# A change to a kernel

A Trainium2 kernel in raw Bass. Each change is traced through the code before it is run; then its result is given, and at the end why.

## The inputs

From the reference program:

~~~python
kernel_name = 'mk_gnn_resnorm_d1_gnn_r8_697fc6'
~~~

The reference program's inputs, by name, type and shape:

~~~text
x: float32 [6250, 256]
src: int32 [100000]
dst: int32 [100000]
L0_gnn_Wq: float32 [256, 256]
L0_gnn_bq: float32 [256]
L0_gnn_Wk: float32 [256, 256]
L0_gnn_bk: float32 [256]
L0_gnn_Wv: float32 [256, 256]
L0_gnn_bv: float32 [256]
L0_gnn_Wp: float32 [256, 256]
L0_gnn_bp: float32 [256]
L0_gnn_ln_g: float32 [256]
L0_gnn_ln_b: float32 [256]
L0_gnn_W1: float32 [1024, 256]
L0_gnn_b1: float32 [1024]
L0_gnn_W2: float32 [256, 1024]
L0_gnn_b2: float32 [256]
~~~

## The kernel

This version passes the check below. Parts that the changes do not touch are left out, as marked.

~~~python
import concourse.bass as bass
from concourse import mybir
from contextlib import ExitStack
P = 128
C, H = 256, 8
HD = C // H
HIDDEN = 4 * C
KC = C // P
FC = HIDDEN // P
ACC = C + H
TILES = 4
SLOTS = 8
HALF_TURN = SLOTS // 2
HALF = 16
WIN = 32
WINDOW_STARTS = (0, 10, 25, 41)
PAIR_TILES = 2 * TILES
# ... lines 18 to 26 left out
SB = 2 * P
X_SLOTS = 5
ST_SLOTS = 4
# ... lines 30 to 47 stand in the diff
    Q_UNITS = EARLY_Q + TURNS - 1
    Q_CHECKED = (PAIRS - 2) // 4
    ROWS = UNITS * SB
    KV_HALVES = sum(kv_halves(u) for u in range(UNITS))
    SUPERBLOCKS = -(-nodes // SB)
    FIRST_ROWS = nodes - (SUPERBLOCKS - 1) * SB
    WINDOWS = -(-nodes // P)
    CHECKED = PAIRS // 4
# ... lines 56 to 63 stand in the diff
    kv_dram = nc.dram_tensor("kv_rows", [KV_HALVES * P, 2 * C], f32).ap()
    q_dram = nc.dram_tensor("q_rows", [Q_UNITS * SB, C], f32).ap()
    agg_dram = nc.dram_tensor("agg_rows", [ROWS, ACC], f32).ap()
    ctx, early = ExitStack(), ExitStack()
    with ctx:
        def sb(name, shape, dt=f32, stack=ctx):
            return stack.enter_context(nc.sbuf_tensor(name, shape, dt))
        def sem(name):
            return ctx.enter_context(nc.semaphore(name))
        iota_row = sb("iota_row", [P, P])
        iota_col = sb("iota_col", [P, 1])
# ... lines 75 to 109 stand in the diff
        onehotT = sb("onehotT", [P, 4, 2 * P])
# ... lines 111 to 117 stand in the diff
        acc_sb = sb("acc_sb", [P, 4, ACC])
        agg_in = sb("agg_in", [P, 2, ACC])
# ... lines 120 to 127 left out
        hT = sb("hT", [P, KC, SB])
# ... lines 129 to 133 left out
        root = sb("root", [P, 4, 6])
        window_base = sb("window_base", [P, 1])
# ... lines 136 to 142 stand in the diff
        xT_parts = sb("xT_parts", [P, 2, 2, KC, SB], f32r, early)
        kv_out = sb("kv_out", [P, ST_SLOTS, 2, 2 * C], f32, early)
# ... lines 145 to 150 stand in the diff
        bank6 = ctx.enter_context(nc.psum_tensor("bank6", [P, 512], f32))
        bank7 = ctx.enter_context(nc.psum_tensor("bank7", [P, 512], f32))
        s_const = sem("constants_ready")
        s_ident = sem("ident_cleared")
        s_placer = sem("place_rows_ready")
# ... lines 156 to 162 stand in the diff
        s_w2 = sem("ffn2_weights_in")
        s_whi = sem("qkv_weights_hi")
        s_wlo = sem("qkv_weights_lo")
        s_bias = sem("bias_parts")
        s_lo = sem("bias_lo_row_in")
# ... lines 168 to 171 left out
        s_mm = sem("kv_projected")
# ... lines 173 to 185 left out
        s_tstart = sem("tile_starts_ready")
        s_start = sem("window_starts_ready")
# ... lines 188 to 193 stand in the diff
        s_qe = sem("q_rows_ready")
        s_prod = sem("prod_ready")
# ... lines 196 to 198 left out
        s_ev = sem("weighted_ready")
# ... lines 200 to 223 left out
        f_ev = sem("ffn1_biased")
# ... lines 225 to 254 left out
        s_gate_sp = sem("gate_sp")
        block = ctx.enter_context(nc.Block())
        def weight_part(t):
            return (slice(t, t + 1), slice(C, 3 * C)) if t < KC else (slice(0, KC), slice(0, C))
# ... lines 259 to 273 stand in the diff
                return TILES
            return sum((n // 2 * PAIR_TILES + 2 * t + n % 2) * P < EDGES for t in range(TILES))
        def pairs_needed(s):
            return min(4 * s + 3, PAIRS) if isinstance(s, int) else 4 * s + 3
        def general_tiles(eng, window_start=None, group_start=None, tile=None, window_end=None):
            with eng.Fori(0, WINDOWS) as w:
# ... lines 280 to 292 left out
        def on_general(eng, path):
            eng.wait_ge(s_flag, 1)
# ... lines 295 to 297 left out
        def gather_rows(rows, index):
            return nc.gpsimd.indirect_dma_start(
                out=rows, out_offset=None, in_=kv_dram,
                in_offset=bass.IndirectOffsetOnAxis(ap=index, axis=0))
# ... lines 302 to 309 left out
        def wv_transposes(bank=bank6):
            for a in range(2):
                for k in range(KC):
                    last = nc.tensor.transpose(bank[:, (a * KC + k) * P:(a * KC + k + 1) * P],
# ... lines 314 to 317 left out
        def bias_matmul(rows, col):
            cols = slice(col, col + rows.shape[1])
            nc.tensor.matmul(rows, one_rows[:], bias_rows[:, cols], start=True, stop=False)
        def out_projection():
            bias_matmul(bank6[:], 0)
            for a in range(2):
                for k in range(KC):
                    last = nc.tensor.matmul(bank6[:, a * C:(a + 1) * C],
# ... lines 326 to 332 left out
        def h_transposes():
            for k in range(KC):
                for a in range(2):
                    last = nc.tensor.transpose(bank7[:, k * SB + a * P:k * SB + (a + 1) * P],
                                               hn[:, a, k * P:(k + 1) * P], ident[:])
            return last
        def scale_hT():
            for k in range(KC):
                last = nc.scalar.activation(hT[:, k], bank7[:, k * SB:(k + 1) * SB], ACT.Identity,
                                            scale=lngb_sb[:, k, 0:1], bias=lngb_sb[:, k, 1:2])
            return last
        def ffn1_pair(pair, bank=bank7):
            for j in range(2):
                f = 2 * pair + j
                for k in range(KC):
                    last = nc.tensor.matmul(bank[:, j * SB:(j + 1) * SB],
# ... lines 349 to 351 left out
        def bias_pair(pair, bank=bank7):
            for j in range(2):
                f = 2 * pair + j
                last = nc.scalar.activation(hid[:, f], bank[:, j * SB:(j + 1) * SB], ACT.Identity,
# ... lines 356 to 359 left out
        def ffn2_part(fs, bank=bank6):
            if fs[0] == 0:
                bias_matmul(bank[:], 2 * C)
            for f in fs:
                for a in range(2):
                    last = nc.tensor.matmul(bank[:, a * C:(a + 1) * C], hid[:, f, a * P:(a + 1) * P],
# ... lines 366 to 370 left out
        def moments(tiles, step):
            rows = [(i, x2[:, i] if i < 2 else z[:, i - 2]) for i in range(tiles.start, tiles.stop)]
            step(*[nc.vector.bn_stats(stats[:, i], v) for i, v in rows])
            nc.vector.sem_inc(s_gate_dve, 1)
# ... lines 375 to 386 left out
        def scale_rows(to, rows, first, tiles=range(2)):
            for a in tiles:
                last = nc.scalar.activation(to[:, a], rows[:, a], ACT.Identity, scale=root[:, first + a, 0:1],
                                            bias=root[:, first + a, 5:6])
            return last
        def norm_rows(to, rows, first):
            for a in range(2):
                last = nc.vector.tensor_scalar(to[:, a], rows[:, a], mv[:, first + a, 0:1],
# ... lines 395 to 411 left out
        def _(sp):
# ... lines 413 to 421 left out
            def load_destination_rows(turn, t):
                cols = bass.ds(turn * (SLOTS * P) + t * (HALF_TURN * P), HALF_TURN * P)
                sp.dma_start(dst_rows[:, t], edge_dstT[:, cols]).then_inc(s_drow[t], 16)
# ... lines 425 to 427 left out
            load_weight(KC)
            sp.dma_start(bkv_sb[:], b_kv.broadcast_to([P, 2 * C])).then_inc(s_bq, 16)
            sp.dma_start(bq_sb[:], b_q.broadcast_to([P, C])).then_inc(s_bq, 16)
            for u in range(1, min(X_SLOTS, UNITS)):
# ... lines 432 to 437 stand in the diff
                load_destination_rows(0, t)
            for u in range(UNITS):
# ... lines 440 to 443 left out
                if u < EARLY_Q:
                    sp.wait_ge(s_qb, u + 1)
                    sp.dma_start(q_dram[u * SB:(u + 1) * SB, :].rearrange("(a p) n -> p a n", p=P), q_out[:, u])\
# ... lines 447 to 455 stand in the diff
            sp.wait_ge(s_qst, 16 * EARLY_Q)
            def pair_base(p):
                sp.sem_inc(s_gate_sp, 1)
                return sp.value_load(bases_sb[0:1, bass.ds(p, 1)], min_val=0, max_val=NODES - 1)
            def load_q_windows(p, slot):
# ... lines 461 to 463 left out
                for i in range(TILES):
                    sp.dma_start(qwin[WIN * i:WIN * (i + 1), slot], q_dram[bass.ds(base + WINDOW_STARTS[i], WIN), :])\
                        .then_inc(s_qwin[slot], 16)
            def load_next_rows(turn, t):
                sp.wait_ge(s_ohT, 4 * turn + 2 * t + 2)
                sp.sem_inc(s_gate_sp, 1)
# ... lines 470 to 476 stand in the diff
                    .then_inc(s_src[buffer], 16)
            def load_q_unit(turn):
                if exists(turn - 1, Q_UNITS - EARLY_Q):
                    sp.wait_ge(f_qm, turn)
                    sp.sem_inc(s_gate_sp, 1)
                sp.dma_start(xq_sb[:], xT[:, bass.ds((turn + EARLY_Q) * SB, SB)].rearrange("(k p) n -> p k n", p=P))\
                    .then_inc(f_xq, 16)
            def store_q_unit(turn):
                sp.wait_ge(f_qb, turn + 1)
                sp.sem_inc(s_gate_sp, 1)
                sp.dma_start(q_dram[bass.ds((turn + EARLY_Q) * SB, SB), :].rearrange("(a p) n -> p a n", p=P), q_next[:])\
                    .then_inc(f_qst, 16)
            def store_sums(p, slot):
                base = pair_base(p)
                sp.wait_ge(s_accc, p + 1)
                if exists(p - 1, PAIRS):
                    sp.sem_inc(s_gate_sp, 1)
                    sp.wait_ge(s_aggst, 16 * p)
                sp.sem_inc(s_gate_sp, 1)
# ... lines 496 to 504 stand in the diff
                if (turn, i) in ((0, 7), (1, 1)):
                    k = turn
                    sp.dma_start(w1_sb[:, k * HIDDEN:(k + 1) * HIDDEN], w1T[k * P:(k + 1) * P, :]).then_inc(s_w1, 16)
                if (turn, i) in ((1, 3), (1, 5)):
                    fs = slice((i // 4) * FC // 2 * P, (i // 4 + 1) * FC // 2 * P)
                    sp.dma_start(w2_sb[:, (i // 4) * FC // 2 * C:(i // 4 + 1) * FC // 2 * C]
                                 .rearrange("p (k n) -> p k n", k=FC // 2),
                                 w2T[fs, :].rearrange("(k p) n -> p k n", p=P)).then_inc(s_w2, 16)
            def load_node_sums(s):
                sp.wait_ge(s_aggst, 16 * pairs_needed(s))
                if exists(s - 1, SUPERBLOCKS):
                    sp.sem_inc(s_gate_sp, 1)
                    sp.wait_ge(f_wv, s)
                sp.sem_inc(s_gate_sp, 1)
                load_sums(s).then_inc(f_agg, 16)
            def load_node_x(s):
                if exists(s - 1, SUPERBLOCKS):
                    sp.wait_ge(f_xx, s)
                sp.sem_inc(s_gate_sp, 1)
                load_x(s).then_inc(f_x, 16)
            def load_last_x(s):
                sp.wait_ge(f_x, 16 * s)
                sp.wait_ge(f_qst, 16 * (Q_UNITS - EARLY_Q))
                sp.sem_inc(s_gate_sp, 1)
                load_x(s, q_next).then_inc(f_x, 16)
            def store_nodes(s):
                sp.wait_ge(f_out, s + 1)
                if exists(s - 1, SUPERBLOCKS):
                    sp.sem_inc(s_gate_sp, 1)
                    sp.wait_ge(f_st, 16 * s)
                sp.sem_inc(s_gate_sp, 1)
# ... lines 536 to 571 left out
            last = SUPERBLOCKS - 1
# ... lines 573 to 575 left out
            for a in range(2):
                sp.wait_ge(f_out, SUPERBLOCKS + a)
                first = (last - 1) * SB + FIRST_ROWS + a * P
                sp.dma_start(out[first:first + P, :], y_out[:, a]).then_inc(f_st, 16)
            sp.wait_ge(f_st, 16 * (SUPERBLOCKS + 1))
            def general():
                sp.sem_inc(g_turn, 1)
                def window(w):
                    sp.wait_ge(g_turn, w * (HALVES * HALF) + 1)
                    sp.sem_inc(s_gate_sp, 1)
                    sp.dma_start(qwin[:, 0], q_dram[bass.ds(w * P, P), :]).then_inc(g_q, 16)
                def group(n, g):
                    sp.wait_ge(g_turn, n * HALF + 1)
                    sp.sem_inc(s_gate_sp, 1)
                    sp.dma_start(src_sb[:, 0], edge_src[:, bass.ds(g * HALF, HALF)]).then_inc(g_src, 16)
                    sp.dma_start(g_dst_sb[:], edge_dst[:, bass.ds(g * HALF, HALF)]).then_inc(g_dst, 16)
                def store(w):
                    sp.wait_ge(g_turn, (w + 1) * (HALVES * HALF) + 1)
                    sp.sem_inc(s_gate_sp, 1)
                    sp.dma_start(agg_dram[bass.ds(w * P, P), :], acc_sb[:, 0]).then_inc(g_st, 16)
                    sp.wait_ge(g_st, 16 * (w + 1))
                    sp.sem_inc(s_gate_sp, 1)
                general_tiles(sp, window_start=window, group_start=group, window_end=store)
                def nodes(s):
                    if exists(s - 1, SUPERBLOCKS):
                        sp.wait_ge(g_out, 16 * s)
                        sp.sem_inc(s_gate_sp, 1)
# ... lines 603 to 605 left out
                    sp.sem_inc(s_gate_sp, 1)
# ... lines 607 to 611 left out
        def _(pool):
            nc.gpsimd.memset(ident[:], 0.0).then_inc(s_ident, 1)
# ... lines 614 to 625 left out
            for i in range(TILES):
# ... lines 627 to 630 left out
            nc.gpsimd.memset(one_rows[:].bitcast(f32), 1.0).then_inc(s_const, 1)
            pool.wait_ge(s_ident, 1)
# ... lines 633 to 638 stand in the diff
            def edges(turn, r, parity):
                for i in range(SLOTS):
                    n = SLOTS * turn + i
# ... lines 642 to 644 left out
                    if i % 4 == 0:
                        pool.wait_ge(s_src[buffer], 16 * (r + 1))
# ... lines 647 to 653 stand in the diff
            def general():
                def group(n, g):
                    pool.wait_ge(g_src, 16 * (n + 1))
                def tile(m, n, i):
                    pool.wait_ge(g_turn, m + 1)
                    pool.sem_inc(s_gate_pool, 1)
                    gather_rows(kv[:, 0, 0, :], src_sb[:, 0, i:i + 1]).then_inc(g_kv[i], 16)
# ... lines 661 to 663 left out
        def _(pe):
            def split_matmul(rows, terms):
                passes = [(l[i], r[j]) for i, j in ((0, 0), (0, 1), (1, 0)) for l, r in terms]
                for n, (lhsT, rhs) in enumerate(passes):
                    last = nc.tensor.matmul(rows, lhsT, rhs, start=(n == 0), stop=(n == len(passes) - 1))
                return last
            def first_rows(rows):
# ... lines 671 to 680 left out
                for k in range(KC):
                    last = nc.tensor.matmul(rows, x_lo[k], w_hi[k], start=False, stop=(k == KC - 1))
                return last
            for u in range(UNITS):
                if u:
                    pe.wait_ge(s_xlo, u + 1)
                for a in range(kv_halves(u)):
# ... lines 688 to 690 left out
                    if n == 0:
                        first_rows(quad[:, 0, :]).then_inc(s_mm, 1)
# ... lines 693 to 696 left out
                    ) for k in range(KC)]).then_inc(s_mm, 1)
# ... lines 698 to 701 left out
                if u == 0:
                    pe.wait_ge(s_whi, KC + 1)
                    pe.wait_ge(s_wlo, KC + 1)
                for a in range(2):
                    rows = (bank4, bank5)[u % 2][:, a * C:(a + 1) * C]
                    last = split_matmul(rows, [(
# ... lines 708 to 710 left out
                last.then_inc(s_qm, 1)
# ... lines 712 to 716 left out
            def q_rows(n, slot, p, uses):
                pe.wait_ge(s_qwin[slot // 2], 64 * uses)
                pe.wait_ge(s_ohT, p + 1)
# ... lines 720 to 722 left out
                for i in range(TILES):
                    rows = slice(WIN * i, WIN * (i + 1))
                    last = nc.tensor.matmul(quad[:, i, 0:C], onehotT[rows, slot // 2, cols], qwin[rows, slot // 2],
                                            start=True, stop=True)
                last.then_inc(s_qe, 1)
            def sums(n, slot, p):
                pe.wait_ge(s_ev, n + 1)
                if slot % 2 == 0 and exists(p - 1, PAIRS):
                    pe.wait_ge(s_accc, p)
                for i in range(TILES):
                    last = nc.tensor.matmul(bank4[WIN * i:WIN * (i + 1), 0:ACC],
                                            onehot[:, slot // 2, TILES * (slot % 2) + i, :], ev[:, slot % 4, i],
                                            start=(slot % 2 == 0 and (i > 0 or not exists(p - 1, PAIRS))),
                                            stop=(slot % 2 == 1), skip_group_check=(i == 0))
                last.then_inc(s_part, 1)
            def project_q(turn):
                pe.wait_ge(f_xq, 16 * (turn + 1))
                if exists(turn - 3, SUPERBLOCKS):
                    pe.wait_ge(f_z, turn - 2)
# ... lines 742 to 749 stand in the diff
                    pe.wait_ge(f_qb, s + 2)
                if exists(s - 2, SUPERBLOCKS):
                    pe.wait_ge(f_z, s - 1)
                wv_transposes().then_inc(f_wvT, 1)
            def project_out(s):
# ... lines 755 to 767 stand in the diff
                if pair == 0 and isinstance(s, int) and s == 0:
                    pe.wait_ge(s_w1, 32)
                if pair > 0:
                    pe.wait_ge(f_ev, 4 * s + pair)
                ffn1_pair(pair).then_inc(f_f1, 1)
            def ffn2(s, part):
                if part == 0 and isinstance(s, int) and s == 0:
# ... lines 775 to 781 left out
                last = ffn2_part(F2_PARTS[part])
                if part == 2:
                    last.then_inc(f_f2, 1)
            def edges(turn, r, parity):
                for i in range(SLOTS):
# ... lines 787 to 793 left out
                    if exists(n - 2, BATCHES):
                        sums(n - 2, (i - 2) % SLOTS, 4 * turn + (i - 2) // 2)
# ... lines 796 to 800 left out
            def node_steps(turn, i):
# ... lines 802 to 807 stand in the diff
                    transpose_wv(turn - 1)
# ... lines 809 to 816 left out
            pe.wait_ge(s_kvb, KV_HALVES)
            pe.wait_ge(s_qb, EARLY_Q)
            pe.wait_ge(s_chk, 8)
# ... lines 820 to 826 stand in the diff
            pe.wait_ge(f_gelu, s - 1)
# ... lines 828 to 848 left out
            pe.wait_ge(s_ev, BATCHES)
# ... lines 850 to 859 left out
            def general():
                def tile(m, n, i):
                    pe.wait_ge(g_oh, m + 1)
                    nc.tensor.transpose(bank4[:, 0:P], g_onehot[:], ident[:]).then_inc(g_ohT, 1)
# ... lines 864 to 869 left out
                def window(w):
                    pe.wait_ge(g_q, 16 * (w + 1))
                    pe.sem_inc(s_gate_pe, 1)
# ... lines 873 to 890 left out
        def _(act):
            def x_high(u):
                act.wait_ge(s_x[u % X_SLOTS], 16 * (u // X_SLOTS + 1))
                if u >= 2:
                    act.wait_ge(s_mm, 2 * u - 2)
                    act.wait_ge(s_qm, min(u - 1, EARLY_Q))
                nc.scalar.activation(xT_parts[:, u % 2, 0], xT_sb[:, u % X_SLOTS], ACT.Copy).then_inc(s_xhi, 1)
            def weight_high(t):
                ks, cols = weight_part(t)
                act.wait_ge(s_w[t], 16)
                nc.scalar.activation(wqkv_sb[:, 0, ks, cols], wqkv_in[:, ks, cols], ACT.Copy).then_inc(s_whi, 1)
            weight_high(0)
            x_high(0)
            for t in range(1, KC + 1):
# ... lines 905 to 910 stand in the diff
                    act.wait_ge(s_ohT, p)
                nc.scalar.activation(distance[:], dst_rows[:, slot // 2, slot % 2 * 2 * P:(slot % 2 + 1) * 2 * P],
                                     ACT.Abs, bias=minus_start[:, bass.ds(p, 1)]).then_inc(s_dist, 1)
# ... lines 914 to 916 left out
                nc.scalar.activation(onehotT[:, slot], distance[:], ACT.Relu, scale=-1.0, bias=one_col[:])                    .then_inc(s_ohT, 1)
            def exponent(n, slot):
                act.wait_ge(s_clip, n + 1)
                if exists(n - 1, BATCHES):
                    act.wait_ge(s_ev, n)
                if exists(n - 4, BATCHES):
                    act.wait_ge(s_part, n - 3)
                first = EX_COL + slot % 2 * TILES * H
# ... lines 925 to 928 left out
            def stage(p, slot):
# ... lines 930 to 932 left out
                nc.scalar.activation(staged[:, slot % 2], bank4[:, 0:ACC], ACT.Copy).then_inc(s_stc, 1)
            def copy_sums(p, slot):
                act.wait_ge(s_mrg, p + 1)
                if exists(p - 4, PAIRS):
                    act.wait_ge(s_aggst, 16 * (p - 3))
# ... lines 938 to 946 stand in the diff
                    act.wait_ge(f_hTp, c)
# ... lines 948 to 963 left out
            def ffn1_bias(s, pair):
# ... lines 965 to 967 left out
                bias_pair(pair).then_inc(f_ev, 1)
            def gelu(s, fs=range(FC)):
                act.wait_ge(f_ev, 4 * s + 4)
# ... lines 971 to 973 left out
            def last_gelus(s):
                act.wait_ge(f_f2, s)
                for f in range(FC):
                    act.wait_ge(f_f1, 4 * s + f // 2 + 1)
                    nc.scalar.activation(hid[:, f], quad[:, (2, 3, 0, 1)[f // 2], f % 2 * SB:(f % 2 + 1) * SB],
# ... lines 979 to 986 stand in the diff
                    copy_wv(turn - 1)
# ... lines 988 to 1014 left out
            act.wait_ge(s_kvb, KV_HALVES)
            act.wait_ge(s_qb, EARLY_Q)
            act.wait_ge(s_const, 9)
            nc.scalar.activation(bank5[:, IOTA_COL:IOTA_COL + WIN], iota_row[:, 0:WIN], ACT.Copy).then_inc(s_iota, 1)
            act.wait_ge(s_start, 1)
            act.wait_ge(s_rise, 2)
# ... lines 1021 to 1026 stand in the diff
            act.wait_ge(f_y, s)
            copy_wvT(bank4).then_inc(f_wvTc, 1)
# ... lines 1029 to 1039 left out
            def general():
                def tile(m, n, i):
                    act.wait_ge(g_ohT, m + 1)
                    nc.scalar.activation(onehotT[:, 0, 0:P], bank4[:, 0:P], ACT.Copy).then_inc(g_ohTc, 1)
# ... lines 1044 to 1062 left out
        def _(dve):
            def x_low(u):
                dve.wait_ge(s_xhi, u + 1)
                nc.vector.tensor_tensor(xT_parts[:, u % 2, 1], xT_sb[:, u % X_SLOTS],
                                        xT_parts[:, u % 2, 0].bitcast(f32), ALU.subtract).then_inc(s_xlo, 1)
            def add_biases(u):
                for a in range(kv_halves(u)):
                    n = 2 * u + a
                    dve.wait_ge(s_mm, n + 1)
# ... lines 1072 to 1105 left out
            def check_step(k):
# ... lines 1107 to 1111 left out
                if k == 1:
# ... lines 1113 to 1117 left out
                    nc.vector.tensor_tensor(by_pair(dloc[:]), by_pair(dloc[:]),
                                            tile_start[:].rearrange("p h i -> p (h i)").unsqueeze(1)
                                            .broadcast_to([P, PAIRS, PAIR_TILES]), ALU.subtract).then_inc(s_dloc, 1)
                if k == 2:
                    nc.vector.tensor_scalar(minus_start[:], bases_sb[:, 0:PAIRS], place_row[:], -1.0,
                                            ALU.add, ALU.mult).then_inc(s_start, 1)
                    nc.vector.tensor_tensor(base_rise[:], bases_sb[:, 1:PAIRS + 1], bases_sb[:, 0:PAIRS],
                                            ALU.subtract).then_inc(s_rise, 1)
# ... lines 1126 to 1133 left out
                if k == 5:
                    nc.vector.tensor_tensor(by_pair(beyond[:]), over_tiles(bases_sb[:, 1:PAIRS + 1]),
                                            by_pair(dst_sb[:]), ALU.subtract)
                    nc.vector.memset(parts[:, 2], -float(NO_NODE)).then_inc(s_chk, 1)
# ... lines 1138 to 1161 left out
            def set_flag():
# ... lines 1163 to 1168 left out
                nc.vector.tensor_tensor(slack[:, PAIRS + CHECKED:PAIRS + CHECKED + Q_CHECKED], q_ends[:],
                                        bases_sb[0:1, 5:PAIRS:4], ALU.subtract).then_inc(s_chk, 1)
# ... lines 1171 to 1177 left out
            def weight_low(t):
                ks, cols = weight_part(t)
                dve.wait_ge(s_whi, t + 1)
                nc.vector.tensor_tensor(wqkv_sb[:, 1, ks, cols], wqkv_in[:, ks, cols],
                                        wqkv_sb[:, 0, ks, cols].bitcast(f32), ALU.subtract).then_inc(s_wlo, 1)
            weight_low(0)
            x_low(0)
            for t in range(1, KC + 1):
                weight_low(t)
            x_low(1)
            dve.wait_ge(s_bq, 32)
            for u in range(UNITS):
# ... lines 1190 to 1195 stand in the diff
            def onehots(p, slot):
                if exists(p - 1, PAIRS):
# ... lines 1198 to 1200 left out
                nc.vector.tensor_tensor(onehot[:, slot],
                                        dloc[:, bass.ds(p * PAIR_TILES, PAIR_TILES)].unsqueeze(2)
                                        .broadcast_to([P, PAIR_TILES, WIN]),
                                        bank5[:, IOTA_COL:IOTA_COL + WIN].unsqueeze(1)
# ... lines 1205 to 1211 stand in the diff
                nc.vector.tensor_tensor(prod[:, slot % 2].rearrange("p (i c) -> p i c", c=C), kv[:, slot, :, 0:C],
                                        quad[:, :, 0:C], ALU.mult).then_inc(s_prod, 1)
            def scores(n, slot):
# ... lines 1215 to 1217 left out
                nc.vector.tensor_reduce(score[:, slot % 2], prod[:, slot % 2].rearrange("p (h d) -> p h d", d=HD),
# ... lines 1219 to 1225 left out
            def weight(n, slot):
                dve.wait_ge(s_exp, n + 1)
                first = EX_COL + slot % 2 * TILES * H
                nc.vector.tensor_tensor(ev[:, slot % 4, :, 0:C].rearrange("p i (h d) -> p i h d", d=HD),
# ... lines 1230 to 1232 left out
                                        ALU.mult).then_inc(s_ev, 1)
# ... lines 1234 to 1264 left out
            def output(s, bank=bank6):
                dve.wait_ge(f_f2, s + 1)
                dve.wait_ge(f_xx, s + 1)
# ... lines 1268 to 1277 stand in the diff
                def step(*instructions):
# ... lines 1279 to 1294 left out
            def node_steps(turn, i):
                if i == 1 and exists(turn - 2, SUPERBLOCKS):
                    residual_twice(turn - 2)
                if i == 2 and exists(turn, Q_UNITS - EARLY_Q):
# ... lines 1299 to 1306 stand in the diff
                if i == 6 and exists(turn - 1, SUPERBLOCKS):
                    norm_roots(turn - 1)
            def edges(turn, r, parity):
                for i in range(SLOTS):
                    n = SLOTS * turn + i
                    if exists(n - 1, BATCHES):
                        clip(n - 1, (i - 1) % SLOTS)
# ... lines 1314 to 1347 left out
            def general():
                dve.wait_ge(g_turn, 1)
                nc.vector.memset(window_base[:], -float(P)).then_inc(g_win, 1)
                def window(w):
# ... lines 1352 to 1359 left out
                    dve.sem_inc(s_gate_dve, 1)
                def group(n, g):
                    dve.wait_ge(g_dst, 16 * (n + 1))
                    nc.vector.tensor_tensor(g_dloc[:], g_dst_sb[:], window_base[:].broadcast_to([P, HALF]),
                                            ALU.subtract).then_inc(g_loc, 1)
                    dve.wait_ge(g_loc, n + 1)
                def tile(m, n, i):
# ... lines 1367 to 1387 left out
                    dve.sem_inc(s_gate_dve, 1)
                def stored(w):
                    dve.wait_ge(g_st, 16 * (w + 1))
                    dve.sem_inc(s_gate_dve, 1)
                general_tiles(dve, window_start=window, group_start=group, tile=tile, window_end=stored)
                def nodes(s):
# ... lines 1394 to 1415 left out
                    dve.sem_inc(s_gate_dve, 1)
                general_nodes(dve, nodes)
            on_general(dve, general)
def kernel(**inputs):
# ... lines 1420 to 1426 left out
    src = np.concatenate([a["src"], np.zeros(fill, a["src"].dtype)])
    dst = np.concatenate([a["dst"], np.full(fill, NO_NODE, a["dst"].dtype)])
    order = np.arange(EDGE_COLS).reshape(PAIRS, TILES, 2).transpose(0, 2, 1).reshape(-1)
    tiles_dst = dst.reshape(EDGE_COLS, P)[order]
    rows_dst = np.full((TURNS * SLOTS, TILES, P), NO_NODE, dst.dtype)
    rows_dst[:BATCHES] = tiles_dst.reshape(BATCHES, TILES, P)
    firsts = np.minimum(np.arange(PAIRS) * PAIR_TILES * P, EDGES - 1)
    bases = np.concatenate([np.zeros(1, dst.dtype), dst[firsts[1:]], np.full(1, NODES - 1, dst.dtype)])
# ... lines 1435 to 1445 stand in the diff
        "edge_src": np.concatenate([src.reshape(EDGE_COLS, P)[order].T, np.zeros((P, 4 * HALF), src.dtype)], axis=1),
        "edge_dst": tiles_dst.T,
        "edge_dstT": np.repeat(rows_dst.transpose(1, 0, 2).reshape(TILES, -1), WIN, axis=0),
# ... lines 1449 to 1452 left out
    arrays = {k: np.ascontiguousarray(v) for k, v in arrays.items()}
# ... lines 1454 to 1459 left out
~~~

## The check

Each version is built for the chip and then run in the instruction-level simulator with its race detector on. The run must end, and the outputs must be finite and agree with the reference within bounds. A version can fail by a data race, a semaphore race, a deadlock, NaN or inf, wrong values, a read of memory that it has not written, or a refusal by the build. The simulator fills memory that was never written with NaN and refuses most reads of bytes that still belong to an earlier tile. The race detector takes semaphore waits and drains, with what follows from them, as order. Queue order serves between TensorE's matmuls and transposes, except in the row-tile case below; on another engine it does not order a compute instruction's write after an earlier compute instruction's read, whatever the distance. It also counts as data races, when nothing orders them, two engines on one PSUM bank and 32-partition quadrant, reads included; two matmuls from different row tiles of one tiling mode into one bank and quadrant; and two Pool instructions in which different Q7 cores both read or both write the same 16 partitions, the cores being counted from each operand's start partition. A wait on an engine's compute instruction covers its earlier compute instructions. Most reads of SBUF or PSUM bytes last written under another tensor's name are refused, padding included.

## Change 1, to the kernel above

~~~diff
--- before.py
+++ after.py
@@ -30,18 +30,23 @@
 EARLY_Q = 2
 CHECK_FROM = 3
 CHECK_STEPS = 13
+BIAS_SPLIT = (14, 16, 18)
+X_TILE = TILES - 1
 EX_COL = 0
 IOTA_COL = 2 * TILES * H
 GENERAL_STEPS = 15 + FC + 2 * NORM_STEPS
 def configure(nodes, edges):
     global NODES, EDGES, BATCHES, PAIRS, TURNS, HALVES, EDGE_COLS, FULL_TILES, REST
     global UNITS, ROWS, SUPERBLOCKS, FIRST_ROWS, WINDOWS, CHECKED, Q_UNITS, Q_CHECKED, LAST_TILES
-    global KV_HALVES
+    global KV_HALVES, LOOPED, LOOP_FROM, X_TILES
     NODES, EDGES = nodes, edges
     HALVES = -(-edges // (P * HALF))
     BATCHES = HALVES * HALF // TILES
     PAIRS = BATCHES // 2
     TURNS = -(-(BATCHES + 3) // SLOTS)
+    LOOPED = max(TURNS - 7, 0) // 2
+    LOOP_FROM = 6 if LOOPED else TURNS - 1
+    X_TILES = [(turn, i) for turn in range(TURNS) for i in x_slots(turn)]
     EDGE_COLS = BATCHES * TILES
     FULL_TILES, REST = divmod(edges, P)
     UNITS = max(-(-(nodes + STORE_ROWS) // SB), EARLY_Q)
@@ -56,8 +61,18 @@
     LAST_TILES = FULL_TILES - (PAIRS - 1) * PAIR_TILES
 def kv_halves(u):
     return 1 if u * SB + P >= NODES else 2
+def x_slots(turn):
+    if not isinstance(turn, int) or LOOP_FROM <= turn < LOOP_FROM + 2 * LOOPED:
+        return (7,)
+    return (5, 7) if turn < 2 else ()
+def x_index(turn, i):
+    return X_TILES.index((turn, i)) if isinstance(turn, int) else turn - LOOP_FROM + X_TILES.index((LOOP_FROM, i))
+def kv_done(turn, i):
+    if isinstance(turn, int):
+        return sum(16 * (TILES - (i in x_slots(u))) for u in range(turn + 1))
+    return (turn - LOOP_FROM) * (16 * (TILES - (i in x_slots(turn)))) + kv_done(LOOP_FROM, i)
 configure(6250, 100000)
-def gnn_program(nc, xT, x, w_qkvT, b_kv, b_q, wpT, b_rows, ln_gb, w1T, b1, w2T, edge_src, edge_dst, edge_dstT,
+def gnn_program(nc, xT, x, x_src, w_qkvT, b_kv, b_q, wpT, b_rows, ln_gb, w1T, b1, w2T, edge_src, edge_dst, edge_dstT,
                 bases, out):
     f32, f32r, i32 = mybir.dt.float32, mybir.dt.float32r, mybir.dt.int32
     ALU, ACT, AX = mybir.AluOpType, mybir.ActivationFunctionType, mybir.AxisListType
@@ -75,35 +90,31 @@
         ident = sb("ident", [P, P])
         one_rows = sb("one_rows", [2, P], f32r)
         one_col = sb("one_col", [P, 1])
-        tile_start = sb("tile_start", [P, 2, TILES])
         place_row = sb("place_row", [P, 1])
         place = sb("place", [P, 2, P])
         minus_start = sb("minus_start", [P, PAIRS])
         node_ends = sb("node_ends", [1, CHECKED])
         q_ends = sb("q_ends", [1, Q_CHECKED])
-        wq_sb = sb("wq_sb", [P, KC * C])
+        wqkv_in = sb("wqkv_in", [P, KC, 3 * C])
         bq_sb = sb("bq_sb", [P, C])
         xq_sb = sb("xq_sb", [P, KC, SB])
         q_next = sb("q_next", [P, 2, C])
         wp_sb = sb("wp_sb", [P, KC * C])
         w1_sb = sb("w1_sb", [P, KC * HIDDEN])
         w2_sb = sb("w2_sb", [P, FC * C])
-        bias_in = sb("bias_in", [1, 4 * C])
-        bias_rows = sb("bias_rows", [2, 4 * C], f32r)
-        bias_lo = sb("bias_lo", [1, 4 * C], f32r)
+        bias_rows = sb("bias_rows", [2, 6 * C], f32r)
         lngb_sb = sb("lngb_sb", [P, KC, 2])
         b1_sb = sb("b1_sb", [P, FC])
         general_flag = sb("general_flag", [1, 1], i32)
         bases_sb = sb("bases_sb", [P, PAIRS + 1], i32)
-        dst_sb = sb("dst_sb", [P, EDGE_COLS], i32)
         dloc = sb("dloc", [P, EDGE_COLS])
-        beyond = sb("beyond", [P, EDGE_COLS])
         base_rise = sb("base_rise", [P, PAIRS])
         carry_all = sb("carry_all", [P, PAIRS])
-        parts = sb("parts", [P, 3, PAIR_TILES + 1])
         margins = sb("margins", [P, 6])
         least = sb("least", [1, 4])
         slack = sb("slack", [1, PAIRS + CHECKED + Q_CHECKED])
+        xg = sb("xg", [P, len(X_TILES), C])
+        xgT = sb("xgT", [P, KC, P])
         src_sb = sb("src_sb", [P, 4, HALF], i32)
         dst_rows = sb("dst_rows", [P, 2, HALF_TURN * P], i32)
         distance = sb("distance", [P, 2 * P])
@@ -111,7 +122,6 @@
         onehot = sb("onehot", [P, 4, PAIR_TILES, WIN])
         staged = sb("staged", [P, 2, ACC])
         qwin = sb("qwin", [P, 4, C])
-        prod = sb("prod", [P, 2, TILES * C])
         score = sb("score", [P, 2, TILES * H])
         clipped = sb("clipped", [P, 2, TILES * H])
         ev = sb("ev", [P, 4, TILES, ACC])
@@ -136,7 +146,13 @@
         g_dst_sb = sb("g_dst_sb", [P, HALF], i32)
         g_dloc = sb("g_dloc", [P, HALF])
         g_onehot = sb("g_onehot", [P, P])
-        wqkv_in = sb("wqkv_in", [P, KC, 3 * C], f32, early)
+        bias_in = sb("bias_in", [1, 6 * C], f32, early)
+        bias_lo = sb("bias_lo", [1, 6 * C], f32r, early)
+        dst_sb = sb("dst_sb", [P, EDGE_COLS], i32, early)
+        beyond = sb("beyond", [P, EDGE_COLS], f32, early)
+        parts = sb("parts", [P, 3, PAIR_TILES + 1], f32, early)
+        tile_start = sb("tile_start", [P, 2, TILES], f32, early)
+        x_src_sb = sb("x_src_sb", [P, len(X_TILES)], i32, early)
         wqkv_sb = sb("wqkv_sb", [P, 2, KC, 3 * C], f32r, early)
         bkv_sb = sb("bkv_sb", [P, 2 * C], f32, early)
         xT_sb = sb("xT_sb", [P, X_SLOTS, KC, SB], f32, early)
@@ -145,6 +161,7 @@
         q_out = sb("q_out", [P, EARLY_Q, 2, C], f32, early)
         early.close()
         kv = sb("kv", [P, SLOTS, TILES, 2 * C])
+        prod = sb("prod", [P, 2, TILES * C])
         quad = ctx.enter_context(nc.psum_tensor("quad", [P, 4, 512], f32))
         bank4 = ctx.enter_context(nc.psum_tensor("bank4", [P, 512], f32))
         bank5 = ctx.enter_context(nc.psum_tensor("bank5", [P, 512], f32))
@@ -156,7 +173,6 @@
         s_place = sem("places_ready")
         s_w = [sem(f"qkv_weights_in{t}") for t in range(KC + 1)]
         s_bq = sem("qkv_biases_in")
-        s_wq = sem("q_weights_in")
         s_rows = sem("node_rows_in")
         s_wp = sem("out_weights_in")
         s_w1 = sem("ffn1_weights_in")
@@ -188,6 +204,13 @@
         s_dist = sem("distances_ready")
         s_qwin = [sem(f"q_window_in{t}") for t in range(4)]
         s_kv = [sem(f"kv_in{t}") for t in range(SLOTS)]
+        s_xsrc = sem("x_sources_in")
+        s_xg = sem("x_rows_in")
+        s_xrow = sem("x_tile_copied")
+        s_xgT = sem("x_rows_transposed")
+        s_xgTc = sem("x_columns_copied")
+        s_xkvm = sem("x_rows_projected")
+        s_xkv = sem("x_kv_ready")
         s_oh = sem("onehots_ready")
         s_ohT = sem("transposed_onehots_ready")
         s_stc = sem("sums_staged")
@@ -259,15 +282,13 @@
         def exists(n, count):
             return 0 <= n < count if isinstance(n, int) else True
         def turns(eng, body):
-            looped = max(TURNS - 7, 0) // 2
-            first = 6 if looped else TURNS - 1
-            for turn in range(first):
+            for turn in range(LOOP_FROM):
                 body(turn, turn // 2, turn % 2)
-            if looped:
-                with eng.Fori(3, 3 + looped) as r:
+            if LOOPED:
+                with eng.Fori(LOOP_FROM // 2, LOOP_FROM // 2 + LOOPED) as r:
                     body(2 * r, r, 0)
                     body(2 * r + 1, r, 1)
-            for turn in range(first + 2 * looped, TURNS):
+            for turn in range(LOOP_FROM + 2 * LOOPED, TURNS):
                 body(turn, turn // 2, turn % 2)
         def gathered(n):
             if not isinstance(n, int) or n < SLOTS:
@@ -432,6 +453,7 @@
                 load_unit(u)
             sp.dma_start(dst_sb[:], edge_dst).then_inc(s_dst, 16)
             sp.dma_start(bases_sb[:], bases.broadcast_to([P, PAIRS + 1])).then_inc(s_dst, 16)
+            sp.dma_start(x_src_sb[:], x_src).then_inc(s_xsrc, 16)
             for h in range(min(4, HALVES)):
                 sp.dma_start(src_sb[:, h], edge_src[:, h * HALF:(h + 1) * HALF]).then_inc(s_src[h], 16)
             for t in range(2):
@@ -447,9 +469,10 @@
                         .then_inc(s_qst, 16)
                 if u + X_SLOTS < UNITS:
                     load_unit(u + X_SLOTS)
+                if u == min(BIAS_SPLIT[2], UNITS - 1):
+                    sp.wait_ge(s_bias, 2)
+                    sp.dma_start(bias_rows[1:2].bitcast(f32), bias_lo[:].bitcast(f32)).then_inc(s_lo, 16)
                 if u == EARLY_Q - 1:
-                    sp.dma_start(wq_sb[:].rearrange("p (k n) -> p k n", k=KC),
-                                 w_qkvT[:, 0:C].rearrange("(k p) n -> p k n", p=P)).then_inc(s_wq, 16)
                     sp.dma_start(bias_in[:], b_rows).then_inc(s_rows, 16)
                     sp.dma_start(lngb_sb[:], ln_gb).then_inc(s_rows, 16)
                     sp.dma_start(b1_sb[:], b1).then_inc(s_rows, 16)
@@ -470,7 +493,7 @@
                 load_destination_rows(turn + 1, t)
             def load_sources(turn, parity, t):
                 for b in range(4):
-                    sp.wait_ge(s_kv[4 * t + b], 64 * (turn + 1))
+                    sp.wait_ge(s_kv[4 * t + b], kv_done(turn, 4 * t + b))
                 sp.sem_inc(s_gate_sp, 1)
                 buffer = 2 * parity + t
                 sp.dma_start(src_sb[:, buffer], edge_src[:, bass.ds((2 * turn + (4 + t)) * HALF, HALF)])\
@@ -496,9 +519,6 @@
                 sp.dma_start(agg_dram[bass.ds(base, STORE_ROWS), :], acc_sb[FIRST_OUT:FIRST_OUT + STORE_ROWS, slot])\
                     .then_inc(s_aggst, 16)
             def load_weights(turn, i):
-                if (turn, i) == (0, 6):
-                    sp.wait_ge(s_bias, 2)
-                    sp.dma_start(bias_rows[1:2].bitcast(f32), bias_lo[:].bitcast(f32)).then_inc(s_lo, 16)
                 if (turn, i) == (0, 5):
                     sp.dma_start(wp_sb[:].rearrange("p (k n) -> p k n", k=KC),
                                  wpT.rearrange("(k p) n -> p k n", p=P)).then_inc(s_wp, 16)
@@ -633,6 +653,13 @@
             pool.wait_ge(s_placer, TILES)
             nc.gpsimd.affine_select(out=ident[:], in_=ident[:], compare_op=ALU.not_equal, fill=1.0,
                                     base=0, pattern=[[-1, P]], channel_multiplier=1).then_inc(s_const, 1)
+            pool.wait_ge(s_xsrc, 16)
+            for k in range(len(X_TILES)):
+                pool.wait_ge(s_mm, min(4 + 2 * k, KV_HALVES))
+                nc.gpsimd.indirect_dma_start(
+                    out=xg[:, k, :], out_offset=None, in_=x,
+                    in_offset=bass.IndirectOffsetOnAxis(ap=x_src_sb[:, k:k + 1], axis=0)).then_inc(s_xg, 16)
+            pool.wait_ge(s_lo, 16)
             for t in range(min(ST_SLOTS, UNITS)):
                 pool.wait_ge(s_kvst[t], 16 * (-(-(UNITS - t) // ST_SLOTS)))
             pool.wait_ge(s_qst, 16 * EARLY_Q)
@@ -647,7 +674,7 @@
                     if exists(n - SLOTS, BATCHES):
                         pool.wait_ge(s_ev, n - SLOTS + 1)
                     pool.sem_inc(s_gate_pool, 1)
-                    for t in range(gathered(n)):
+                    for t in range(X_TILE if i in x_slots(turn) else gathered(n)):
                         col = (i % 4) * TILES + t
                         gather_rows(kv[:, i, t, :], src_sb[:, buffer, col:col + 1]).then_inc(s_kv[i], 16)
             turns(pool, edges)
@@ -742,8 +769,24 @@
                 for a in range(2):
                     for k in range(KC):
                         last = nc.tensor.matmul(bank6[:, a * C:(a + 1) * C], xq_sb[:, k, a * P:(a + 1) * P],
-                                                wq_sb[:, k * C:(k + 1) * C], start=(k == 0), stop=(k == KC - 1))
+                                                wqkv_in[:, k, 0:C], start=(k == 0), stop=(k == KC - 1))
                 last.then_inc(f_qm, 1)
+            def transpose_x(turn, i):
+                if exists(turn - 2, SUPERBLOCKS):
+                    pe.wait_ge(f_ev, 4 * (turn - 1))
+                k = x_index(turn, i)
+                pe.wait_ge(s_xrow, k + 1)
+                if exists(k - 1, len(X_TILES)):
+                    pe.wait_ge(s_xkv, k)
+                for j in range(KC):
+                    last = nc.tensor.transpose(bank7[:, j * P:(j + 1) * P], distance[:, j * P:(j + 1) * P], ident[:])
+                last.then_inc(s_xgT, 1)
+            def project_x(turn, i):
+                pe.wait_ge(s_xgTc, x_index(turn, i) + 1)
+                bias_matmul(bank7[:], 4 * C)
+                for j in range(KC):
+                    last = nc.tensor.matmul(bank7[:], xgT[:, j], wqkv_in[:, j, C:3 * C], start=False, stop=(j == KC - 1))
+                last.then_inc(s_xkvm, 1)
             def transpose_wv(s):
                 pe.wait_ge(f_wv, s + 1)
                 if exists(s + 1, Q_UNITS - EARLY_Q):
@@ -755,13 +798,13 @@
                 pe.wait_ge(f_wvTc, s + 1)
                 if isinstance(s, int) and s == 0:
                     pe.wait_ge(s_wp, 16)
-                    pe.wait_ge(s_bias, 2)
-                    pe.wait_ge(s_lo, 16)
                 out_projection().then_inc(f_y, 1)
             def transpose_h(s):
                 pe.wait_ge(f_hn, s + 1)
                 if exists(s - 1, SUPERBLOCKS):
                     pe.wait_ge(f_ev, 4 * s)
+                if 7 in x_slots(s + 1):
+                    pe.wait_ge(s_xkv, x_index(s + 1, 7) + 1)
                 h_transposes().then_inc(f_hTp, 1)
             def ffn1(s, pair):
                 pe.wait_ge(f_hT, s + 1)
@@ -802,6 +845,10 @@
                 ends = isinstance(turn, int) and turn == TURNS - 1
                 if i <= 3 and exists(turn - 2, SUPERBLOCKS):
                     ffn1(turn - 2, i)
+                if i + 3 in x_slots(turn):
+                    transpose_x(turn, i + 3)
+                if i + 2 in x_slots(turn):
+                    project_x(turn, i + 2)
                 if i == 1 and exists(turn, Q_UNITS - EARLY_Q):
                     project_q(turn)
                 if i == 3 and exists(turn - 1, SUPERBLOCKS):
@@ -820,7 +867,8 @@
             nc.tensor.transpose(bank6[0:1, 0:P], margins[:, 4:5], ident[:]).then_inc(s_chkT, 1)
             pe.wait_ge(s_iota, 1)
             q_rows(0, 0, 0, 1)
-            pe.wait_ge(s_wq, 16)
+            pe.wait_ge(s_bias, 2)
+            pe.wait_ge(s_lo, 16)
             pe.wait_ge(s_chk, 11)
             turns(pe, edges)
             s = SUPERBLOCKS - 1
@@ -905,6 +953,9 @@
                 weight_high(t)
             for u in range(1, UNITS):
                 x_high(u)
+                if u == min(BIAS_SPLIT[0], UNITS - 1):
+                    act.wait_ge(s_rows, 16 * 3)
+                    nc.scalar.activation(bias_rows[0:1], bias_in[:], ACT.Copy).then_inc(s_bias, 1)
             def transposed_onehots(p, slot, uses):
                 act.wait_ge(s_drow[slot // 2], 16 * uses)
                 if exists(p - 1, PAIRS):
@@ -938,9 +989,22 @@
                 nc.scalar.activation(acc_sb[:, slot], bank4[:, 0:ACC], ACT.Copy).then_inc(s_accc, 1)
             def select_carry(p, slot):
                 nc.scalar.activation(place[:, slot % 2, 0:1], carry_all[:, bass.ds(p, 1)], ACT.Copy).then_inc(s_csel, 1)
-            def split_biases():
-                act.wait_ge(s_rows, 16 * 3)
-                nc.scalar.activation(bias_rows[0:1], bias_in[:], ACT.Copy).then_inc(s_bias, 1)
+            def copy_x_rows(turn, i):
+                act.wait_ge(s_ohT, 4 * turn + (i - 5) // 2 + 3)
+                nc.scalar.activation(distance[:], xg[:, bass.ds(x_index(turn, i), 1), :].rearrange("p k n -> p (k n)"),
+                                     ACT.Copy).then_inc(s_xrow, 1)
+            def copy_x_columns(turn, i):
+                k = x_index(turn, i)
+                act.wait_ge(s_xgT, k + 1)
+                if exists(k - 1, len(X_TILES)):
+                    act.wait_ge(s_xkvm, k)
+                nc.scalar.activation(xgT[:].rearrange("p k n -> p (k n)"), bank7[:, 0:KC * P], ACT.Copy)\
+                    .then_inc(s_xgTc, 1)
+            def copy_x_kv(turn, i):
+                act.wait_ge(s_xkvm, x_index(turn, i) + 1)
+                if exists(turn - 1, TURNS):
+                    act.wait_ge(s_ev, SLOTS * (turn - 1) + i + 1)
+                nc.scalar.activation(kv[:, i, X_TILE, :], bank7[:], ACT.Copy).then_inc(s_xkv, 1)
             def norm_h(c):
                 act.wait_ge(f_ln, NORM_STEPS * (c + 1))
                 if exists(c - 1, SUPERBLOCKS):
@@ -979,8 +1043,12 @@
                                          ACT.Gelu, bias=b1_sb[:, f:f + 1]).then_inc(f_tail, 1)
             def node_steps(turn, i):
                 ends = isinstance(turn, int) and turn == TURNS - 1
-                if i == 4 and isinstance(turn, int) and turn == 0:
-                    split_biases()
+                if i + 1 in x_slots(turn):
+                    copy_x_kv(turn, i + 1)
+                if i + 4 in x_slots(turn):
+                    copy_x_rows(turn, i + 4)
+                if i + 3 in x_slots(turn):
+                    copy_x_columns(turn, i + 3)
                 if i <= 3 and exists(turn - 2, SUPERBLOCKS):
                     ffn1_bias(turn - 2, i)
                 if i == 3 and exists(turn - 1, SUPERBLOCKS):
@@ -1021,6 +1089,7 @@
             act.wait_ge(s_place, 2)
             for p in range(2):
                 transposed_onehots(p, p, 1)
+            act.wait_ge(s_xg, 16 * len(X_TILES))
             turns(act, edges)
             s = SUPERBLOCKS - 1
             act.wait_ge(f_wvT, s + 1)
@@ -1190,6 +1259,10 @@
                 add_biases(u)
                 if u + 2 < UNITS:
                     x_low(u + 2)
+                if u == min(BIAS_SPLIT[1], UNITS - 1):
+                    dve.wait_ge(s_bias, 1)
+                    nc.vector.tensor_tensor(bias_lo[:], bias_in[:], bias_rows[0:1].bitcast(f32), ALU.subtract)\
+                        .then_inc(s_bias, 1)
                 for k in range(CHECK_STEPS):
                     if u == min(CHECK_FROM + k, UNITS - 1):
                         check_step(k)
@@ -1205,7 +1278,9 @@
                                         .broadcast_to([P, PAIR_TILES, WIN]),
                                         ALU.is_equal).then_inc(s_oh, 1)
             def products(n, slot, turn):
-                dve.wait_ge(s_kv[slot], 64 * turn + 16 * gathered(n))
+                dve.wait_ge(s_kv[slot], kv_done(turn, slot) - 16 * (TILES - gathered(n)))
+                if slot in x_slots(turn):
+                    dve.wait_ge(s_xkv, x_index(turn, slot) + 1)
                 dve.wait_ge(s_qe, n + 1)
                 if exists(n - 2, BATCHES):
                     dve.wait_ge(s_score, n - 1)
@@ -1268,10 +1343,6 @@
                 if exists(s - 1, SUPERBLOCKS):
                     dve.wait_ge(f_out, s)
                 output_sum(bank).then_inc(f_z, 1)
-            def split_biases():
-                dve.wait_ge(s_bias, 1)
-                nc.vector.tensor_tensor(bias_lo[:], bias_in[:], bias_rows[0:1].bitcast(f32), ALU.subtract)\
-                    .then_inc(s_bias, 1)
             def norm_tiles(c):
                 return slice(0 if exists(c, SUPERBLOCKS) else 2, 4 if exists(c - 2, SUPERBLOCKS) else 2)
             def norm_step(c, steps):
@@ -1299,8 +1370,6 @@
                     q_bias(turn)
                 if i == 3 and exists(turn - 1, SUPERBLOCKS):
                     normalise(turn - 1)
-                if i == 5 and isinstance(turn, int) and turn == 0:
-                    split_biases()
                 if i == 5 and exists(turn - 1, SUPERBLOCKS):
                     residual(turn - 1)
                     norm_moments(turn - 1)
@@ -1435,11 +1504,12 @@
     arrays = {
         "xT": np.concatenate([x.T, np.zeros((C, (Q_UNITS + 1) * SB - NODES), x.dtype)], axis=1),
         "x": x,
+        "x_src": src.reshape(EDGE_COLS, P)[order][[(SLOTS * turn + i) * TILES + X_TILE for turn, i in X_TILES]].T,
         "w_qkvT": np.concatenate([a[p + "Wq"], a[p + "Wk"], a[p + "Wv"]], axis=0).T,
         "b_kv": np.concatenate([a[p + "bk"], a[p + "bv"]])[None],
         "b_q": a[p + "bq"][None],
         "wpT": a[p + "Wp"].T,
-        "b_rows": np.concatenate([a[p + "bp"], a[p + "bp"], a[p + "b2"], a[p + "b2"]])[None],
+        "b_rows": np.concatenate([a[p + "bp"], a[p + "bp"], a[p + "b2"], a[p + "b2"], a[p + "bk"], a[p + "bv"]])[None],
         "ln_gb": np.stack([a[p + "ln_g"], a[p + "ln_b"]], axis=1).reshape(KC, P, 2).transpose(1, 0, 2),
         "w1T": a[p + "W1"].T, "b1": a[p + "b1"].reshape(FC, P).T,
         "w2T": a[p + "W2"].T,
~~~

### Trace

1. The hunks in order.
 - Constants, `LOOPED`, `LOOP_FROM`, `X_TILES`, and helpers `x_slots`, `x_index`, `kv_done`; new input `x_src`.
 - SBUF: `wqkv_in` becomes permanent and replaces `wq_sb`; `bias_rows` widens to 6C; `xg`, `xgT` are new; `bias_in`, `bias_lo`, `dst_sb`, `beyond`, `parts`, `tile_start`, `x_src_sb` go into the early region; `prod` goes after `kv`.
 - Semaphores: `s_wq` goes, seven `s_x...` arrive; `turns` uses the globals.
 - SP: loads `x_src_sb`; sends `bias_lo` at u=18; `load_sources` waits on `kv_done`.
 - Pool: gathers `xg`, waits `s_lo`, gathers 3 tiles in x slots.
 - PE: `project_q` uses `wqkv_in`; `transpose_x` and `project_x` use bank7; `transpose_h` gains a wait; bias waits move.
 - ACT: bias split at u=14; three copy steps through `distance`, `xgT`, `kv`.
 - DVE: bias low part at u=16; new `products` waits.
 - Host: `x_src`, and `b_rows` with bk and bv.

2. Counts. 100000 edges give HALVES=49, BATCHES=196, PAIRS=98, TURNS=25, LOOPED=9, LOOP_FROM=6. X_TILES is (0,5),(0,7),(1,5),(1,7), then (6..23, 7): 22 entries. In the loop `x_index` gives turn 6 → 4 and turn 23 → 21. `kv_done(6,7)` is 48+48+4·64+48=400, and each later loop turn adds 48. Pool issues three gathers of 16 in those slots, so the values match. In turn 24 the slot is 3 for n=195, no x slot, and the subtraction of 16·(4−gathered) keeps the old rule.

3. Are the new matmul operands ready? PE waits `s_whi` KC+1, and ACT reached those after `s_w[t]`, so all of `wqkv_in` has landed. `bias_rows` columns 4C:6C are 512 fp32, one bank. Before `turns`, PE waits `s_bias` 2 and `s_lo` 16. SP at u=18 waits `s_bias` 2, met by ACT after u=14 and DVE after u=16; neither needs SP's later work. Closed.

4. Does bank7 clash with ffn1 and the h transposes? In turn 6, `transpose_x(turn, 7)` is at i=4 and waits `f_ev` 20, which covers all four pairs of superblock 4. `project_x` at i=5 waits `s_xgTc`; ACT's `copy_x_kv` at i=6 waits `s_xkvm`; `h_transposes` wait `s_xkv`. Slot 5 runs only in turns 0 and 1, where ffn1 does not exist. At i=4 of turn 0, PE's `transpose_x` for slot 7 waits `s_xkv` 1, and ACT at i=4 issues `copy_x_kv` before `copy_x_columns`. Bank7 is handed over by semaphores throughout.

5. `distance` is shared with `transposed_onehots`. `copy_x_rows` waits `s_ohT` 4·turn+3 at i=1 and 4·turn+4 at i=3, so earlier Relu reads are done. ACT learns that PE has read the rows in `copy_x_columns` at i=2 and i=4. Would a one-hot step overwrite `distance` between? The calls are in the left-out lines; the counts 3 and 4 fit calls at even steps, after that step's `copy_x_columns`, which would be safe. This stays undecided but consistent. `xgT` is rewritten only after `s_xkvm` k.

6. Are the ACT writes into `kv` ordered? `kv[:, 5, 3]` and `kv[:, 7, 3]` lie over early bytes. ACT passed `s_kvb` KV_HALVES before the turns. The `kv_out` stores that the second one meets are waited for by Pool before its first gather into `kv`. ACT's `exponent` steps ahead of i=6 wait on scores, hence on `s_kv`, hence on Pool's waits, as far as the printed lines show. From turn 1 on, `s_ev` 8·(turn−1)+i+1 protects the earlier reader. Closed.

7. Early region by bytes per partition: `bias_in` 0–6143, `bias_lo` to 12287, `dst_sb` to 15423, `beyond` to 18559, `parts` 108 bytes, `tile_start` 32, then `x_src_sb` 88 bytes at about 18700, shifted only slightly by any padding. One `kv` slot is 8192 bytes, one tile 2048. Slot 2, tile 1 is 18432–20479. So `x_src_sb` lies under `kv[:, 2, 1, :]`, which Pool gathers in turn 0.

8. Who frees each of those? `dst_sb`, `beyond`, `parts` and `tile_start` are read by check steps at u=3 to 15 on DVE. Pool waits for all `s_kvst`, whose stores follow DVE's `s_kvb`, and a wait on a DVE instruction covers its earlier ones. `bias_in` and `bias_lo` are closed by `pool.wait_ge(s_lo, 16)`.

9. `x_src_sb` is read by `bass.IndirectOffsetOnAxis(ap=x_src_sb[:, k:k + 1], axis=0)` in 22 Pool DMAs, the last issued after `s_mm` 46. Their completion is `s_xg`. The only wait on it printed is `act.wait_ge(s_xg, 16 * len(X_TILES))` on ACT. Pool then waits `s_lo`, `s_kvst`, `s_qst`, and for n=2 `s_src[0]`. Does any of these follow `s_xg`? `s_lo`, `s_kvst` and `s_qst` come from SP stores that hang on DVE and ACT projection work before ACT's wait; `s_src[0]` at 16 is an early SP load. None does. For n below 8 there is no `s_ev` wait.

10. Does Pool queue order serve? The Trainium skill's DMA page says that DMAs through the same engine are not ordered and that the completion semaphore is the order a kernel author has. The check says that queue order outside TensorE does not order a compute instruction's write after an earlier compute instruction's read at any distance. In practice the last index read is long past, but the detector takes no time as order. In the edge loop the older index buffer `src_sb` is rewritten only after `s_kv` waits, so index reads are otherwise fenced there by the gather's semaphore. Lines 642–644 are left out, but their place inside the edge loop offers no shown `s_xg` wait.

11. Space. Permanent buffers grow by about 7 KB and the shared region from 65536 to 73728 bytes. The left-out allocations prevent a total, so a refusal cannot be derived.

12. Forecast: arithmetic, bank7 and the weight reuse close. The fault is the turn 0 gather into `kv[:, 2, 1, :]` over `x_src_sb`, with no wait on the index readers; it stands on every schedule if the detector records the index read. A data race is the more likely result; a pass remains if index reads count as finished at issue.

Verdict before the run: it fails with a data race (chance of passing: 40 in 100).

### Result

The version failed with a data race.

~~~text
RaceCondition: Single-core race (core 0)
WRITE(kv) without proper synchronization with prior op READ(x_src_sb) that updates x_rows_in to 16, but this WRITE only waited on x_rows_in >= 0. The current op is SDMA packets on SWDGE queue 0 (qPoolDynamic) engines 0,1,2,3,4,5,6,7,8,9,10,11,12,13,14,15 (#31 on engine 0).
Prior Instruction I-2842 :  PL DMACopy out=[dt.float32@xg_set:[[5632, 128], [1, 256]]] in=[dt.float32@x_set:[[256, 6250], [1, 256]], dt.int32@x_src_sb_set:[[22, 128], [1, 1]], R[Pool_last_index_2840]] queue=qPoolDynamic mode=Copy oob_is_err=True cce_op=AluOpType.bypass single_packet=False ant_dge_precooked=False  update:S[x_rows_in]+=16
Current Instruction I-2966 :  PL DMACopy out=[dt.float32@kv_set+4608:[[16384, 128], [1, 512]]] in=[dt.float32@kv_rows_set:[[512, 6272], [1, 512]], dt.int32@src_sb_set+9:[[64, 128], [1, 1]], R[Pool_last_index_2964]] queue=qPoolDynamic mode=Copy oob_is_err=True cce_op=AluOpType.bypass single_packet=False ant_dge_precooked=False  update:S[kv_in2]+=16
~~~

## Trying a fix

Step 9 found this. I-2842 is the k = 0 gather reading `x_src_sb` (`x_rows_in` to 16); I-2966 writes `kv_set+4608`, slot 2 tile 1, from byte 18432. Only ACT waits on `s_xg`; Pool needs that wait at 16·22 = 352 before its edge gathers.

~~~diff
--- before.py
+++ after.py
@@ -660,4 +660,5 @@
                     out=xg[:, k, :], out_offset=None, in_=x,
                     in_offset=bass.IndirectOffsetOnAxis(ap=x_src_sb[:, k:k + 1], axis=0)).then_inc(s_xg, 16)
+            pool.wait_ge(s_xg, 16 * len(X_TILES))
             pool.wait_ge(s_lo, 16)
             for t in range(min(ST_SLOTS, UNITS)):
~~~

All 22 gathers are issued before the wait and add 16 each, so 352 is reached; they wait only on `s_xsrc` and `s_mm`, so no cycle arises. Every later Pool gather then follows every index read. `prod` lies over late early-region bytes, but DVE reaches it through `s_kv`, hence through Pool's store waits. The risk left is a hidden fault in the `distance` or bank7 handovers, whose left-out call order looks consistent. Chance of passing: 77 in 100.

The patched version passed the check.

The run confirms that the Pool wait closes the reported race, and the check found no second fault behind it; the patched version was not run on a chip. It cures the fault and keeps the whole change. Given up is any overlap of `xg` gathers with the first `kv` gathers. "They wait only on `s_xsrc` and `s_mm`" is loose: Pool also passes `s_ident` and `s_placer` first. A permanent `x_src_sb` would also remove the overlap, if its 88 bytes per partition fit, which the printed lines do not show. The forecast on `distance` and bank7 leaned on left-out calls.

## Why change 1 failed

A write over bytes that an indirect DMA reads as its index must be ordered after that read, for instance by a wait on the gather's completion semaphore, or by a wait for something that follows it. By the check's rule, queue order on Pool does not order a compute instruction's write after an earlier compute instruction's read, and the message shows that it did not order this gather's write into `kv` after the index read either. Within one ring a later packet's write does come after an earlier packet's read, but the message gives SDMA packets only for the current op, none for the index read.

Before the change there was no `x_src_sb`; in the edge loop the permanent `src_sb` was refilled only after waits on `s_kv`, and the `s_kvst` and `s_qst` waits guarded the early region.

Harm on a chip is unclear (not run). The DMA page of the Trainium skill says that within one queue of one engine an earlier descriptor has finished reading, though perhaps not writing, when a later one completes, that nothing orders DMAs across the engines, and that the completion semaphore is the order a kernel author has.

The trace in hindsight. The forecast was right. Steps 7 and 9 decided it: one placed `x_src_sb` under the tile that the message names, the other found that no Pool wait follows `s_xg`. The result settles step 10's doubt, since no wait in the left-out lines of the edge loop helps, and step 12's "if index reads count as finished at issue": the checker does not count the index read as finished at issue, and here it was still open at the write into `kv`. Step 10's remark that the last index read is "long past" in practice rests on nothing printed. Step 5 rested on left-out calls, step 6 partly on left-out score lines, step 8 on left-out store lines, and step 11 could form no total. The failing version was built and run, which rules out a refusal for space. The patched version differs from it by one Pool wait and passed, so the check found no fault in the handovers of steps 5, 6 and 8, with that wait in place.

To carry over. When a change puts the index tensor of an indirect DMA into a region that is later reused, check that the engine issuing the overwriting instruction is ordered after that DMA's completion, as by a wait on its completion semaphore or on something that follows it; a wait on another engine helps only if the writer also waits for something after it.
